# A change to a kernel

A Trainium2 kernel in raw Bass. Each change is traced through the code before it is run; then its result is given, and at the end why.

## The inputs

From the reference program:

~~~python
kernel_name = 'mk_decoder_postln_d2_seqx_r8_8c6f00'
~~~

The reference program's inputs, by name, type and shape:

~~~text
x: float32 [16, 56, 256]
ctx_2048: float32 [16, 1500, 256]
mask_BxS2_ff1: float32 [16, 1500]
mask_1xSxS2_ff0: float32 [1, 56, 1500]
L0_attn_ln_gamma: float32 [256]
L0_attn_ln_beta: float32 [256]
L0_attn_W_in: float32 [768, 256]
L0_attn_b_in: float32 [768]
L0_attn_short_w: float32 [768, 3]
L0_attn_short_b: float32 [768]
L0_attn_k: float32 [256, 512]
L0_attn_conv_bias: float32 [256]
L0_attn_W_out: float32 [256, 256]
L0_attn_b_out: float32 [256]
L0_xattn_Wq: float32 [256, 256]
L0_xattn_bq: float32 [256]
L0_xattn_Wk: float32 [256, 256]
L0_xattn_bk: float32 [256]
L0_xattn_Wv: float32 [256, 256]
L0_xattn_bv: float32 [256]
L0_xattn_Wqf: float32 [64, 16]
L0_xattn_Wkf: float32 [64, 16]
L0_xattn_Wo: float32 [256, 256]
L0_xattn_bo: float32 [256]
L0_ffn_wg: float32 [8, 256]
L0_ffn_w1: float32 [8, 256, 352]
L0_ffn_w2: float32 [8, 176, 256]
L1_attn_w_q: float32 [256, 256]
L1_attn_w_k: float32 [256, 256]
L1_attn_w_v: float32 [256, 256]
L1_attn_w_o: float32 [256, 256]
L1_xattn_Wq: float32 [256, 2048]
L1_xattn_bq: float32 [2048]
L1_xattn_Wk: float32 [256, 512]
L1_xattn_bk: float32 [512]
L1_xattn_Wv: float32 [256, 512]
L1_xattn_bv: float32 [512]
L1_xattn_Wo: float32 [2048, 256]
L1_xattn_qn_w: float32 [128]
L1_xattn_kn_w: float32 [128]
L1_ffn_gate_w: float32 [16, 256]
L1_ffn_w_gate: float32 [16, 176, 256]
L1_ffn_w_up: float32 [16, 176, 256]
L1_ffn_w_down: float32 [16, 256, 176]
~~~

## The kernel

This version passes the check below. Parts that the changes do not touch are left out, as marked.

~~~python
from contextlib import ExitStack
import concourse.bass as bass
from concourse import mybir
F32 = mybir.dt.float32
BF16 = mybir.dt.bfloat16
ALU = mybir.AluOpType
ACT = mybir.ActivationFunctionType
AX = mybir.AxisListType
P = 128
B = 16
S = 56
SP = 64
# ... lines 13 to 19 left out
for _name, _n in (("gamma", 2), ("beta", 2), ("b_in", 6), ("short_w", 18), ("short_b", 6), ("conv_bias", 2),
                  ("filt", 64), ("bq0", 2), ("bk0", 2), ("bq1", 16), ("bk1", 4), ("bv1", 4), ("qn", 1), ("kn", 1)):
# ... lines 22 to 25 left out
    def __init__(self, eng, sem, base=0):
        self.eng, self.sem, self.base, self.n = eng, sem, base, 0
# ... lines 28 to 36 left out
class Env:
# ... lines 38 to 52 left out
        self.ps = ctx.enter_context(nc.psum_tensor("ps", [P, 8, 512], F32))
    def sb(self, ctx, name, shape, dt):
        return ctx.enter_context(self.nc.sbuf_tensor(name, shape, dt))
    def sem(self, name):
        self.stage_sems.append(self.nc.alloc_semaphore(name))
        return self.stage_sems[-1]
# ... lines 59 to 62 left out
    def col(self, name, i=0):
        at = COLS[name] + i
        return self.cols[:, at:at + 1]
# ... lines 66 to 118 left out
def long_conv_layer(env):
    nc, dram, ps = env.nc, env.dram, env.ps
# ... lines 121 to 124 left out
    with ExitStack() as ctx:
# ... lines 126 to 208 left out
        def _(act):
            act.wait_ge(small_loaded, 32)
            for u in range(NT // 2):
                act.wait_ge(pre.t_ready, u + 1)
                for k in range(KD):
                    m = act.activation(env.x_chan[:, k, u * 2 * P:(u + 1) * 2 * P],
                                       ps[:, u % 2, k * 2 * P:(k + 1) * 2 * P], ACT.Identity,
                                       bias=env.col("beta", k), scale=env.col("gamma", k))
                m.then_inc(pre.chan_ready, 1)
            for i in range(2 * NE):
                e, h = i // 2, i % 2
                act.wait_ge(up_ps, i + 1)
                act.activation(up[:, e, 2 * SP + h * HALF:2 * SP + (h + 1) * HALF], ps[:, 2 + i % 6, :],
                               ACT.Identity, bias=env.col("b_in", e)).then_inc(up_ready, 1)
            for n, s in enumerate(order):
                act.activation(diag[:, n, :], env.ident[:, :], ACT.Copy,
                               scale=env.col("filt", TAPS + s % TAPS)).then_inc(diag_ready, 1)
# ... lines 226 to 233 left out
        def _(v):
# ... lines 235 to 239 left out
            def short_conv(e):
                v.wait_ge(up_ready, 2 * e + 2)
                c.link(v.tensor_scalar(tap[:, 0, :], up[:, e, 2 * SP:], env.col("short_w", 3 * e + 2),
                                       env.col("short_b", e), ALU.mult, ALU.add))
                c.link(v.scalar_tensor_tensor(tap[:, 1, :], up[:, e, SP:SP + TOK], env.col("short_w", 3 * e + 1),
                                              tap[:, 0, :], ALU.mult, ALU.add))
                c.link(v.scalar_tensor_tensor(uc[:, e, :], up[:, e, 0:TOK], env.col("short_w", 3 * e),
# ... lines 247 to 253 left out
            c.link(v.tensor_scalar(y[:, 0, :], uc[:, 4, :], env.col("conv_bias", 0), None, ALU.mult))
            for s in order:
                lo, hi = max(s, 0), min(B + s, B)
                c.link(v.scalar_tensor_tensor(shifted(y, 0, 0, lo, hi), shifted(uc, 4, s, lo, hi),
                                              env.col("filt", s % TAPS), shifted(y, 0, 0, lo, hi),
# ... lines 259 to 264 left out
            c.link(v.scalar_tensor_tensor(y[:, 1, :], uc[:, 5, :], env.col("conv_bias", 1), y[:, 1, :],
# ... lines 266 to 279 left out
NS = 1500
TT = 125
NTT = NS // TT
GT = 4
NG = NTT // GT
GN = GT * TT
# ... lines 286 to 289 left out
def context_state(env):
    nc, dram, ps = env.nc, env.dram, env.ps
    with ExitStack() as ctx:
# ... lines 293 to 301 left out
        kh = env.sb(ctx, "kh", [P, NG, 2, GN], BF16)
        kl = env.sb(ctx, "kl", [P, NG, 2, GN], BF16)
# ... lines 304 to 310 left out
        c_loaded = [env.sem(f"cs_c_loaded{g}") for g in range(NG)]
# ... lines 312 to 335 left out
        def _(sp):
# ... lines 337 to 341 left out
            with sp.Fori(0, B) as i:
                for g in range(NG):
                    sp.wait_ge(c_ready, i * NG + g + 1)
                    sp.dma_start(c32[:, :, g * GN:(g + 1) * GN],
                                 dram["ctx_t"][i, :, :, g * GN:(g + 1) * GN]).then_inc(c_loaded[g], 16)
        @block.gpsimd
        def _(pool):
            pool.sem_inc(c_ready, NG)
# ... lines 350 to 355 left out
            with pool.Fori(0, B) as i:
                for g in range(NG):
                    pool.wait_ge(c_hi, i * NG + g + 1)
                    at = slice(g * GN, (g + 1) * GN)
                    pool.tensor_tensor(cl[:, :, at], c32[:, :, at], ch[:, :, at], ALU.subtract).then_inc(c_ready, 1)
        @block.tensor
        def _(pe):
            cs = (ch, cl)
            def keys(i, g):
                pe.wait_ge(c_ready, i * NG + g + 1 + NG)
                for c in range(2):
                    pe.wait_ge(kt_ready, (i * NG + g + 1) * 2 + c - 1)
                    for n, (k, (a, b)) in enumerate((k, ab) for k in range(KD) for ab in THREE):
                        m = pe.matmul(ps[:, c, 0:GN], wk(a, k, c), cs[b][:, k, g * GN:(g + 1) * GN],
# ... lines 370 to 377 left out
            def features(i, t):
                g, j = t // GT, t % GT
                for c in range(2):
                    n = 2 * t + c
                    if j == 0:
                        pe.wait_ge(kt_ready, (i * NG + g + 1) * 2 + c + 1)
                    pe.wait_ge(f_ready, i * 2 * NTT + n + 1)
                    for q, (a, b) in enumerate(THREE):
                        m = pe.matmul(ps[0:TT, 3 + n % 3, :], (kh, kl)[a][:, g, c, j * TT:(j + 1) * TT], wf(b),
# ... lines 387 to 403 left out
            def batch(i, last):
                for t in range(NTT):
                    if t % GT == 0:
                        g = t // GT + 1
                        if g < NG:
# ... lines 409 to 423 left out
        def _(act):
            def keys(i, g):
                for c in range(2):
                    act.wait_ge(kt_ps, (i * NG + g) * 2 + c + 1)
                    act.activation(kh[:, g, c, :], ps[:, c, 0:GN], ACT.Identity,
                                   bias=env.col("bk0", c)).then_inc(kt_hi, 1)
            def context(i, g):
                act.wait_ge(c_loaded[g], 16 * (i + 1))
                at = slice(g * GN, (g + 1) * GN)
                act.activation(ch[:, :, at], c32[:, :, at], ACT.Copy).then_inc(c_hi, 1)
            def batch(i, last):
                for t in range(NTT):
                    if t % GT == 0:
                        g = t // GT + 1
                        if g < NG:
# ... lines 439 to 467 left out
        def _(v):
            def keys(i, g):
                for c in range(2):
                    v.wait_ge(kt_hi, (i * NG + g) * 2 + c + 1)
                    v.scalar_tensor_tensor(kl[:, g, c, :], ps[:, c, 0:GN], env.col("bk0", c), kh[:, g, c, :],
                                           ALU.add, ALU.subtract).then_inc(kt_ready, 1)
            def batch(i, last):
                for t in range(NTT):
                    if t % GT == 0:
                        g = t // GT + 1
                        if g < NG:
# ... lines 479 to 511 left out
def linear_query(env):
    nc, dram, ps = env.nc, env.dram, env.ps
    HALF = TOK // 2
    with ExitStack() as ctx:
# ... lines 516 to 591 left out
        def _(act):
            for i in range(4):
                act.wait_ge(q_ps, i + 1)
                act.activation(qt[:, i // 2, i % 2 * HALF:(i % 2 + 1) * HALF], ps[:, i, :], ACT.Identity,
                               bias=env.col("bq0", i // 2)).then_inc(q_ready, 1)
# ... lines 597 to 624 left out
        env.kvbd = env.sb(ctx, "kvbd", [P, B, NPAIR, KVW], F32)
# ... lines 626 to 629 left out
def experts(env, tag, E, TOPK, renorm, names):
    nc, dram, ps = env.nc, env.dram, env.ps
# ... lines 632 to 634 left out
    N = HB * S
# ... lines 636 to 654 left out
        before = env.sb(ctx, f"{tag}_before", [P, E, E], F32)
        rank = env.sb(ctx, f"{tag}_rank", [P, NT, E], F32)
        wt = env.sb(ctx, f"{tag}_wt", [P, NT, E], F32)
        sem = lambda n: env.sem(f"{tag}_{n}")
# ... lines 659 to 867 left out
def ternary_attention_stage(env):
    nc, dram, ps = env.nc, env.dram, env.ps
# ... lines 870 to 872 left out
    with ExitStack() as ctx:
# ... lines 874 to 892 left out
        sem = lambda n: env.sem(f"ta_{n}")
# ... lines 894 to 931 left out
        def _(pe):
# ... lines 933 to 961 left out
            def weigh(t):
                pe.wait_ge(e_ready, t + 1)
                for g in range(4):
                    if t:
                        pe.wait_ge(p_ready, (t - 1) * 4 + g + 1)
                    for n in range(4):
                        m = pe.transpose(ps[0:S, 2 + g, n * P:(n + 1) * P], sc[:, t % 2, 4 * g + n, :], env.ident[:, :])
                    m.then_inc(p_ps, 1)
                pe.wait_ge(p_ready, 4 * t + 4)
                if t >= 2:
                    pe.wait_ge(o_used, t - 1)
                for h in range(2):
                    for n in range(NH):
                        m = pe.matmul(ps[h * SP:(h + 1) * SP, 6 + t % 2, n * HD:(n + 1) * HD],
                                      pt[:, n, h * SP:(h + 1) * SP], val[0:S, 2 * t + h, n * HD:(n + 1) * HD],
                                      start=(n == 0), stop=(n == NH - 1), skip_group_check=True)
                m.then_inc(o_ps, 1)
            pe.wait_ge(val_ready, B)
            scores(0)
            for t in range(NT):
                if t + 1 < NT:
                    scores(t + 1)
                weigh(t)
# ... lines 985 to 1089 left out
        env.qbuf = env.sb(ctx, "qbuf", [P, B + 1, 2, GH * S], BF16)
# ... lines 1091 to 1093 left out
def grouped_queries(env):
    nc, dram, ps, qbuf = env.nc, env.dram, env.ps, env.qbuf
    HB = B // 2
    N = HB * S
# ... lines 1098 to 1100 left out
    with ExitStack() as ctx:
# ... lines 1102 to 1108 left out
        sq = env.sb(ctx, "gq_sq", [P, 2, N], F32)
# ... lines 1110 to 1113 left out
        sem = lambda n: env.sem(f"gq_{n}")
# ... lines 1115 to 1139 left out
        def _(pe):
            pe.wait_ge(split_ready, 2)
            for j in range(U + 2):
# ... lines 1143 to 1150 left out
                if 0 <= j - 1 < U:
# ... lines 1152 to 1155 left out
                    for t in range(4):
                        m = pe.matmul(ps[0:QT, 3 + i % 2, t:t + 1], sq[:, i % 2, t * QT:(t + 1) * QT],
# ... lines 1158 to 1162 left out
                    if i >= 2:
                        pe.wait_ge(q_done, i - 1)
                    pe.matmul(ps[:, 5 + i % 2, 0:N], env.ones[0:QT, :],
                              dg[:, i % 2, :, :].rearrange("p t q -> p (t q)"), start=True, stop=True).then_inc(rb_ps, 1)
        @block.scalar
        def _(act):
            act.wait_ge(loaded, 16)
            act.activation(wh[:, :, :], w[:, :, :], ACT.Copy).then_inc(w_hi, 1)
            for i in range(U):
                h = i // 2
                act.wait_ge(q_ps, i + 1)
                if i >= 4:
                    act.wait_ge(q_done, i - 3)
                if i >= 2:
                    act.wait_ge(ss_ps, i - 1)
                act.activation(q32[:, i % 4, :], ps[:, i % 3, 0:N], ACT.Identity, bias=env.col("bq1", h))
                act.activation(sq[:, i % 2, :], ps[:, i % 3, 0:N], ACT.Square, bias=env.col("bq1", h)).then_inc(q_copied, 1)
        @block.vector
        def _(v):
            c = Count(v, v_own)
            v.tensor_scalar(coef[:, :], env.col("qn"), env.col("kn"), GD ** -0.5, ALU.mult, ALU.mult)
            c.link(v.tensor_copy(xh[:, :, :], env.x_chan[:, :, :]))
            v.tensor_tensor(xl[:, :, :], env.x_chan[:, :, :], xh[:, :, :], ALU.subtract).then_inc(split_ready, 1)
            v.wait_ge(w_hi, 1)
            v.tensor_tensor(wl[:, :, :], w[:, :, :], wh[:, :, :], ALU.subtract).then_inc(split_ready, 1)
            for j in range(U + 2):
                if j < U:
                    v.wait_ge(ss_ps, j + 1)
                    if j >= 2:
                        v.wait_ge(rs_ready, j - 1)
                    v.tensor_scalar(var[:, j % 2, :], ps[0:QT, 3 + j % 2, 0:4], 1.0 / GD, 1e-6,
                                    ALU.mult, ALU.add).then_inc(var_ready, 1)
                if j >= 2:
                    i = j - 2
                    h, f = i // 2, i % 2
                    v.wait_ge(rb_ps, i + 1)
                    c.link(v.scalar_tensor_tensor(qn[:, i % 2, :], q32[:, i % 4, :], coef[:, 0:1], ps[:, 5 + i % 2, 0:N],
                                                  ALU.mult, ALU.mult))
                    hi, lo = (qbuf[:, 1 + f * HB:1 + (f + 1) * HB, part, h * S:(h + 1) * S] for part in range(2))
                    src = qn[:, i % 2, :].rearrange("p (b s) -> p b s", s=S)
                    c.link(v.tensor_copy(hi, src))
                    v.tensor_tensor(lo, src, hi, ALU.subtract).then_inc(q_done, 1)
                if j < U:
                    v.wait_ge(rs_ready, j + 1)
                    v.tensor_tensor(dg[:, j % 2, :, :], bcast(env.ident[0:QT, 0:QT], 1, 4),
                                    bcast(rs[:, j % 2, :], 2, QT), ALU.mult).then_inc(dg_ready, 1)
def grouped_context(env):
    nc, dram, ps, qbuf = env.nc, env.dram, env.ps, env.qbuf
    CH = 3
    CT = NTT // CH
    BANK = (0, 1, 7)
    with ExitStack() as ctx:
        c32 = env.sb(ctx, "gc_c32", [P, KD, NS], F32)
        ch = env.sb(ctx, "gc_ch", [P, KD, NS], BF16)
        cl = env.sb(ctx, "gc_cl", [P, KD, NS], BF16)
        wh = env.sb(ctx, "gc_wh", [P, 2, KD, GKV * GD], BF16)
        wl = env.sb(ctx, "gc_wl", [P, 2, KD, GKV * GD], BF16)
        mask = env.sb(ctx, "gc_mask", [TT, NTT, S], F32)
        kh = env.sb(ctx, "gc_kh", [P, 2, NS], BF16)
        kl = env.sb(ctx, "gc_kl", [P, 2, NS], BF16)
        vb = env.sb(ctx, "gc_vb", [TT, GKV, NTT, VW], BF16)
        s = env.sb(ctx, "gc_s", [TT, 2, NTT, QN], F32)
        ph = env.sb(ctx, "gc_ph", [TT, 2, NTT, QN], BF16)
        pl = env.sb(ctx, "gc_pl", [TT, 2, NTT, QN], BF16)
        kvar = env.sb(ctx, "gc_kvar", [TT, 2, NTT], F32)
        rk = env.sb(ctx, "gc_rk", [TT, 2, NTT], F32)
        mt = env.sb(ctx, "gc_mt", [HQ, 2], F32)
        dg = env.sb(ctx, "gc_dg", [HQ, 2, HQ], F32)
        ro = env.sb(ctx, "gc_ro", [HQ, 2], F32)
        orow = env.sb(ctx, "gc_orow", [HQ, 2, GD], F32)
        sql = env.sb(ctx, "gc_sql", [P, NS], BF16)
        one16 = env.sb(ctx, "gc_one16", [P, 1], BF16)
        sqh = env.z[:, 4:, :].rearrange("p t d -> p (t d)")[:, 0:NS // 2].bitcast(BF16)
        sq = env.x_chan[:, :, :].rearrange("p k n -> p (k n)")[:, 0:NS]
        m4 = env.z[0:TT, 0:4, :].rearrange("p t d -> p (t d)")[:, 0:GT * QN].rearrange("p (t q) -> p t q", q=QN)
        sem = lambda n: env.sem(f"gc_{n}")
        w_loaded, w_hi, w_ready = sem("w_loaded"), sem("w_hi"), sem("w_ready")
        ones_ready = sem("ones_ready")
        c_loaded = [sem(f"c_loaded{g}") for g in range(NG)]
        c_hi = sem("c_hi")
# ... lines 1243 to 1248 stand in the diff
        var_ready = sem("var_ready")
        rk_ready = sem("rk_ready")
        v_ps, v_hi, v_ready = sem("v_ps"), sem("v_hi"), sem("v_ready")
        s_ps = sem("s_ps")
        s_used = sem("s_used")
        v_own = sem("v_own")
        mx_ready = sem("mx_ready")
        mt_ps = sem("mt_ps")
        dg_ready = sem("dg_ready")
        mb_ps = sem("mb_ps")
        d_ready = sem("d_ready")
        e_ready = sem("e_ready")
        p_hi, p_ready = sem("p_hi"), sem("p_ready")
        pv_ps = sem("pv_ps")
        ro_ready = sem("ro_ready")
        o_ready = sem("o_ready")
        ot_ps, ot_ready = sem("ot_ps"), sem("ot_ready")
        block = ctx.enter_context(nc.Block())
        def run(step):
            step(None, None, (0, 0))
            step(None, (0, 0), (0, 1))
            def batch(b, last):
                unit = lambda n: (b + n // GKV, n % GKV) if n < GKV or not last else None
                for k in range(GKV):
                    step(unit(k), unit(k + 1), unit(k + 2))
            return batch
        def units(eng, step):
            batch = run(step)
            with eng.Fori(0, B - 1) as b:
                batch(b, False)
            batch(B - 1, True)
        def number(unit):
            return unit[0] * GKV + unit[1]
        def renews(unit):
            if unit is None or unit[1] < GKV - 1 or (isinstance(unit[0], int) and unit[0] == B - 1):
                return None
            return unit[0] + 1
        @block.sync
        def _(sp):
            for n, name in enumerate(("wk1", "wv1")):
                sp.dma_start(c32[:, :, n * 512:(n + 1) * 512],
                             dram[name].rearrange("(k p) e -> p k e", p=P)).then_inc(w_loaded, 16)
            sp.dma_start(mask[:, :, :], dram["mask_t"]).then_inc(w_loaded, 16)
            sp.wait_ge(w_ready, 2)
            with sp.Fori(0, B) as b:
                for g in range(NG):
                    sp.wait_ge(c_ready, b * NG + g + 1)
                    sp.dma_start(c32[:, :, g * GN:(g + 1) * GN],
                                 dram["ctx_t"][b, :, :, g * GN:(g + 1) * GN]).then_inc(c_loaded[g], 16)
        def group(g):
            return slice(g * GN, (g + 1) * GN)
        @block.gpsimd
        def _(pool):
            pool.sem_inc(c_ready, NG)
            pool.memset(one16[:, :], 1.0)
            pool.memset(vb[:, :, :, 128:130], 1.0).then_inc(ones_ready, 1)
            pool.wait_ge(w_hi, 2)
            for n in range(2):
                pool.tensor_tensor(wl[:, n, :, :], c32[:, :, n * 512:(n + 1) * 512], wh[:, n, :, :],
                                   ALU.subtract).then_inc(w_ready, 1)
            def context(b, g):
                pool.wait_ge(c_hi, b * NG + g + 1)
                pool.tensor_tensor(cl[:, :, group(g)], c32[:, :, group(g)], ch[:, :, group(g)],
                                   ALU.subtract).then_inc(c_ready, 1)
            def low(unit, n):
                at = slice(n * CT, (n + 1) * CT)
                pool.wait_ge(p_hi, number(unit) * CH + n + 1)
                h = unit[1] % 2
                pool.tensor_tensor(pl[:, h, at, :], s[:, h, at, :], ph[:, h, at, :], ALU.subtract).then_inc(p_ready, 1)
            def step(w, s_, p):
                if renews(s_) is not None:
                    context(renews(s_), 1)
# ... lines 1321 to 1327 stand in the diff
                    pool.tensor_tensor(rk[:, p[1] % 2, :], kvar[:, p[1] % 2, :], env.minus_half[0:TT, 0:NTT],
                                       ALU.pow).then_inc(rk_ready, 1)
                if s_:
                    for n in range(CH):
                        low(s_, n)
                if renews(p) is not None:
                    context(renews(p), 0)
            for g in range(NG):
                context(0, g)
            units(pool, step)
        @block.tensor
        def _(pe):
            cs = (ch, cl)
            def keys(p, g):
                b, k = p
                if k == 0:
                    pe.wait_ge(c_ready, b * NG + g + 1 + NG)
                pe.wait_ge(v_ready, number(p) * NG + g + 1)
                for n, (c, (p1, p2)) in enumerate((c, ab) for c in range(KD) for ab in THREE):
                    m = pe.matmul(ps[:, BANK[g], 0:GN], (wh, wl)[p1][:, 0, c, k * GD:(k + 1) * GD],
                                  cs[p2][:, c, group(g)], start=(n == 0), stop=(n == 5))
                m.then_inc(k_ps, 1)
            def squares(p, g):
                pe.wait_ge(sq_ready, number(p) * NG + g + 1)
                for t in range(g * GT, (g + 1) * GT):
                    for part in (sqh, sql):
                        m = pe.matmul(ps[0:TT, 4, QN + t:QN + t + 1], part[:, t * TT:(t + 1) * TT], one16[:, :],
                                      start=(part is sqh), stop=(part is sql))
                if g == NG - 1:
                    m.then_inc(ss_ps, 1)
            def values(p, g):
                pe.wait_ge(k_ready, number(p) * NG + g + 1)
                for t in range(GT):
                    at = slice((g * GT + t) * TT, (g * GT + t + 1) * TT)
                    for n, (c, (p1, p2)) in enumerate((c, ab) for c in range(KD) for ab in THREE):
                        m = pe.matmul(ps[0:TT, BANK[g], t * GD:(t + 1) * GD], cs[p1][:, c, at],
                                      (wh, wl)[p2][:, 1, c, p[1] * GD:(p[1] + 1) * GD],
                                      start=(n == 0), stop=(n == 5))
                m.then_inc(v_ps, 1)
            def scores(unit, g):
                b, k = unit
                u = number(unit)
                if g == 0:
                    pe.wait_ge(k_ready, (u + 1) * NG)
                for t in range(g * GT, (g + 1) * GT):
                    if t % 2 == 0:
                        pe.wait_ge(s_used, u * (NTT // 2) + t // 2 + 1)
                    o = t % 2 * QN
                    for n, (p1, p2) in enumerate(THREE):
                        m = pe.matmul(ps[0:TT, 2 + t // 2 % 2, o:o + QN], (kh, kl)[p1][:, k % 2, t * TT:(t + 1) * TT],
                                      qbuf[:, b + 1, p2, k * QN:(k + 1) * QN], start=(n == 0), stop=(n == 2))
                    if t % 2:
                        m.then_inc(s_ps, 1)
            def weigh(w, n):
                k, u = w[1], number(w)
                if n == 0:
                    pe.wait_ge(v_ready, (u + 2) * NG)
                    pe.wait_ge(o_ready, u + 1)
                pe.wait_ge(p_ready, u * CH + n + 1)
                for t in range(n * CT, (n + 1) * CT):
                    for f in range(2):
                        for i, (p, lo, cols) in enumerate(((ph, 0, 129), (ph, 130, 128), (pl, 0, 129))):
                            m = pe.matmul(ps[0:HQ, 6, f * 130:f * 130 + cols], p[:, k % 2, t, f * HQ:(f + 1) * HQ],
                                          vb[:, k, t, lo:lo + cols], start=(t == 0 and f == 0 and i == 0),
                                          stop=(t == NTT - 1), skip_group_check=True)
                if n == CH - 1:
                    m.then_inc(pv_ps, 1)
            def maxima(unit):
                u = number(unit)
                pe.wait_ge(mx_ready, u + 1)
                if not (isinstance(u, int) and u == 0):
                    pe.wait_ge(d_ready, u * CH)
                for f in range(2):
                    m = pe.transpose(ps[0:HQ, 5, f * TT:(f + 1) * TT], m4[:, 0, f * HQ:(f + 1) * HQ],
                                     env.ident[0:TT, 0:TT])
                m.then_inc(mt_ps, 1)
            def spread(unit):
                pe.wait_ge(dg_ready, number(unit) + 1)
                pe.matmul(ps[0:TT, 5, 2 * TT:2 * TT + QN], env.ones[0:HQ, 0:TT],
                          dg[:, :, :].rearrange("p f q -> p (f q)"), start=True, stop=True).then_inc(mb_ps, 1)
            def turn(w, p):
                u = number(w)
                pe.wait_ge(o_ready, u + 2)
                if p:
                    pe.wait_ge(var_ready, number(p) + 1)
                for f in range(2):
                    m = pe.transpose(ps[:, 4, f * HQ:(f + 1) * HQ], orow[:, f, :], env.ident[0:HQ, 0:HQ])
                m.then_inc(ot_ps, 1)
            def step(w, s_, p):
                if s_:
                    scores(s_, 0)
                    scores(s_, 1)
                    values(s_, 1)
                    scores(s_, 2)
                if p:
                    keys(p, 0)
                if s_:
                    values(s_, 2)
                if p:
                    keys(p, 1)
                    if w:
# ... lines 1429 to 1449 stand in the diff
                if w:
                    if not p:
                        pe.wait_ge(ot_ready, number(w) + 1)
                    turn(w, p)
            pe.wait_ge(w_ready, 2)
            pe.wait_ge(ones_ready, 1)
            units(pe, step)
        @block.scalar
        def _(act):
            act.sem_inc(ot_ready, 1)
            act.sem_inc(o_ready, 1)
            act.wait_ge(w_loaded, 48)
            for n in range(2):
                act.activation(wh[:, n, :, :], c32[:, :, n * 512:(n + 1) * 512], ACT.Copy).then_inc(w_hi, 1)
            def context(b, g):
                act.wait_ge(c_loaded[g], 16 * (b + 1))
# ... lines 1466 to 1474 stand in the diff
                               ps[0:TT, BANK[g], :].rearrange("p (t d) -> p t d", t=GT), ACT.Copy).then_inc(v_hi, 1)
            def exps(unit, n):
                at = slice(n * CT, (n + 1) * CT)
                act.wait_ge(d_ready, number(unit) * CH + n + 1)
                act.activation(s[:, unit[1] % 2, at, :], s[:, unit[1] % 2, at, :], ACT.Exp).then_inc(e_ready, 1)
            def high(unit, n):
                at = slice(n * CT, (n + 1) * CT)
                act.wait_ge(e_ready, number(unit) * CH + n + 1)
                act.activation(ph[:, unit[1] % 2, at, :], s[:, unit[1] % 2, at, :], ACT.Copy).then_inc(p_hi, 1)
            def step(w, s_, p):
                def rest(g):
                    if s_:
                        values(s_, g)
                        if renews(s_) is not None:
                            context(renews(s_), g)
                rest(1)
                if p:
                    keys(p, 0)
                rest(2)
                if p:
                    keys(p, 1)
                    keys(p, 2)
                if s_:
                    for n in range(CH - 1):
                        exps(s_, n)
                        high(s_, n)
                if w:
                    act.wait_ge(pv_ps, number(w) + 1)
                    act.wait_ge(ro_ready, number(w) + 1)
                    for f in range(2):
                        m = act.activation(orow[:, f, :], ps[0:HQ, 6, f * 130:f * 130 + GD], ACT.Copy,
                                           scale=ro[:, f:f + 1])
                    m.then_inc(o_ready, 1)
                if s_:
                    exps(s_, CH - 1)
                    high(s_, CH - 1)
                if p:
                    values(p, 0)
                    if renews(p) is not None:
                        context(renews(p), 0)
                if w:
                    b, k = w
                    act.wait_ge(ot_ps, number(w) + 1)
                    act.activation(qbuf[:, b, :, :].rearrange("p a n -> p (a n)").bitcast(F32)[:, k * QN:(k + 1) * QN],
                                   ps[:, 4, 0:QN], ACT.Identity, bias=env.col("bv1", k)).then_inc(ot_ready, 1)
            for g in range(NG):
                context(0, g)
            act.wait_ge(ones_ready, 1)
            units(act, step)
        @block.vector
        def _(v):
            v.sem_inc(s_used, 2)
            v.sem_inc(v_ready, NG)
            OWN = 4
            def keys(p, g):
                v.wait_ge(k_hi, number(p) * NG + g + 1)
                v.scalar_tensor_tensor(kl[:, p[1] % 2, group(g)], ps[:, BANK[g], 0:GN], env.col("bk1", p[1]),
                                       kh[:, p[1] % 2, group(g)], ALU.add, ALU.subtract).then_inc(k_ready, 1)
            def variance(p):
                v.wait_ge(ss_ps, number(p) + 1)
                v.tensor_scalar(kvar[:, p[1] % 2, :], ps[0:TT, 4, QN:QN + NTT], 1.0 / GD, 1e-6,
                                ALU.mult, ALU.add).then_inc(var_ready, 1)
            def values(p, g):
                v.wait_ge(v_hi, number(p) * NG + g + 1)
                at = slice(g * GT, (g + 1) * GT)
                v.tensor_tensor(vb[:, p[1], at, 130:VW], ps[0:TT, BANK[g], :].rearrange("p (t d) -> p t d", t=GT),
                                vb[:, p[1], at, 0:GD], ALU.subtract).then_inc(v_ready, 1)
            def scaled(unit, g):
                k, u = unit[1], number(unit)
                if g == 0:
                    v.wait_ge(rk_ready, u + 1)
                for t in range(g * GT, (g + 1) * GT):
                    if t % 2 == 0:
                        v.wait_ge(s_ps, u * (NTT // 2) + t // 2 + 1)
                    o = t % 2 * QN
                    m = v.scalar_tensor_tensor(s[:, k % 2, t, :].rearrange("p (a q) -> p a q", q=S),
                                               ps[0:TT, 2 + t // 2 % 2, o:o + QN].rearrange("p (a q) -> p a q", q=S),
                                               rk[:, k % 2, t:t + 1], bcast(mask[:, t, :], 1, GR), ALU.mult, ALU.add)
                    if t % 2:
                        m.then_inc(s_used, 1)
            def first_tiles(unit):
                k, u = unit[1], number(unit)
# ... lines 1557 to 1560 left out
            def tree(unit, c):
                k, u = unit[1], number(unit)
# ... lines 1563 to 1567 left out
            def peaks(unit, c):
                v.wait_ge(mt_ps, number(unit) + 1)
# ... lines 1570 to 1573 left out
            def difference(unit, n):
                at = slice(n * CT, (n + 1) * CT)
                v.wait_ge(mb_ps, number(unit) + 1)
                v.tensor_tensor(s[:, unit[1] % 2, at, :], s[:, unit[1] % 2, at, :],
                                bcast(ps[0:TT, 5, 2 * TT:2 * TT + QN], 1, CT), ALU.subtract).then_inc(d_ready, 1)
            def step(w, s_, p):
# ... lines 1580 to 1600 left out
                if w:
                    v.wait_ge(pv_ps, number(w) + 1)
# ... lines 1603 to 1606 left out
    nc, dram, ps = env.nc, env.dram, env.ps
# ... lines 1608 to 1613 left out
        sem = lambda n: env.sem(f"go_{n}")
# ... lines 1615 to 1663 left out
        env = Env(nc, ctx, dram, out)
# ... lines 1665 to 1668 left out
def _layouts(i):
# ... lines 1670 to 1684 left out
    NS = 1500
# ... lines 1686 to 1732 left out
~~~

## The check

Each version is built for the chip and then run in the instruction-level simulator with its race detector on. The run must end, and the outputs must be finite and agree with the reference within bounds. A version can fail by a data race, a semaphore race, a deadlock, NaN or inf, wrong values, a read of memory that it has not written, or a refusal by the build. The simulator fills memory that was never written with NaN and refuses most reads of bytes that still belong to an earlier tile. The race detector takes semaphore waits and drains, with what follows from them, as order. Queue order serves between TensorE's matmuls and transposes, except in the row-tile case below; on another engine it does not order a compute instruction's write after an earlier compute instruction's read, whatever the distance. It also counts as data races, when nothing orders them, two engines on one PSUM bank and 32-partition quadrant, reads included; two matmuls from different row tiles of one tiling mode into one bank and quadrant; and two Pool instructions in which different Q7 cores both read or both write the same 16 partitions, the cores being counted from each operand's start partition. A wait on an engine's compute instruction covers its earlier compute instructions. Most reads of SBUF or PSUM bytes last written under another tensor's name are refused, padding included.

## Change 1, to the kernel above

~~~diff
--- before.py
+++ after.py
@@ -1243,6 +1243,7 @@
         c_ready = sem("c_ready")
         k_ps = sem("k_ps")
         k_hi = sem("k_hi")
+        sq_hi = sem("sq_hi")
         sq_ready = sem("sq_ready")
         k_ready = sem("k_ready")
         ss_ps = sem("ss_ps")
@@ -1321,7 +1322,7 @@
                     context(renews(s_), 2)
                 if p:
                     for g in range(NG):
-                        pool.wait_ge(k_hi, number(p) * NG + g + 1)
+                        pool.wait_ge(sq_hi, number(p) * NG + g + 1)
                         pool.tensor_tensor(sql[:, group(g)], sq[:, group(g)], sqh[:, group(g)],
                                            ALU.subtract).then_inc(sq_ready, 1)
                     pool.wait_ge(var_ready, number(p) + 1)
@@ -1429,21 +1430,22 @@
                         pe.wait_ge(ot_ready, number(w) + 1)
                     if s_:
                         pe.wait_ge(var_ready, number(p))
-                    squares(p, 0)
                 if s_:
                     maxima(s_)
                 if p:
+                    squares(p, 0)
                     keys(p, 2)
                 if s_:
                     spread(s_)
+                if w:
+                    weigh(w, 0)
                 if p:
                     squares(p, 1)
                 if w:
-                    weigh(w, 0)
+                    weigh(w, 1)
                 if p:
                     squares(p, 2)
                 if w:
-                    weigh(w, 1)
                     weigh(w, 2)
                 if p:
                     values(p, 0)
@@ -1466,9 +1468,11 @@
                 act.activation(ch[:, :, group(g)], c32[:, :, group(g)], ACT.Copy).then_inc(c_hi, 1)
             def keys(p, g):
                 act.wait_ge(k_ps, number(p) * NG + g + 1)
-                act.activation(kh[:, p[1] % 2, group(g)], ps[:, BANK[g], 0:GN], ACT.Identity, bias=env.col("bk1", p[1]))
                 act.activation(sqh[:, group(g)], ps[:, BANK[g], 0:GN], ACT.Square, bias=env.col("bk1", p[1]))
-                act.activation(sq[:, group(g)], ps[:, BANK[g], 0:GN], ACT.Square, bias=env.col("bk1", p[1])).then_inc(k_hi, 1)
+                act.activation(sq[:, group(g)], ps[:, BANK[g], 0:GN], ACT.Square,
+                               bias=env.col("bk1", p[1])).then_inc(sq_hi, 1)
+                act.activation(kh[:, p[1] % 2, group(g)], ps[:, BANK[g], 0:GN], ACT.Identity,
+                               bias=env.col("bk1", p[1])).then_inc(k_hi, 1)
             def values(p, g):
                 act.wait_ge(v_ps, number(p) * NG + g + 1)
                 act.activation(vb[:, p[1], g * GT:(g + 1) * GT, 0:GD],
~~~

### Trace

1. The hunks, all in `grouped_context`.
- Hunk 1 adds semaphore `sq_hi`.
- Hunk 2 makes the Pool subtraction into `sql` wait on `sq_hi` in place of `k_hi`; it touches `sq`, `sqh`, `sql`, `sq_ready`.
- Hunk 3 reorders TensorE: `squares(p, 0)` moves after `maxima(s_)`, `weigh(w, 0)` moves before `squares(p, 1)`, `weigh(w, 1)` before `squares(p, 2)`. Banks 4, 5, 6.
- Hunk 4 reorders ScalarE `keys`: `sqh`, then `sq` with `sq_hi`, then `kh` with `k_hi`. It reads banks `BANK` = (0, 1, 7).

2. Counts. `NTT` = 12, `NG` = 3. `sq_hi` rises once per `keys(p, g)` call, from ScalarE alone, exactly as `k_hi` does. Pool waits for `number(p) * NG + g + 1`: unit 0 needs 1, 2, 3; unit 5 needs 16, 17, 18; the last unit needs the final three increments. One increment meets each value. One more semaphore is small growth; the stage total cannot be formed.

3. Does Pool read `sqh` and `sq` too early? `sq_hi` sits on the `sq` write, which follows the `sqh` write, and a wait covers earlier instructions of that engine. Pool touches no PSUM and no `kh`, so the earlier signal loses nothing it needs.

4. Bank `BANK[g]` and `kh`. VectorE `keys` waits on `k_hi`, which is still on the last of the three ScalarE reads of the bank, now the `kh` write. `kl` therefore sees `kh`, and the two engines do not overlap on the bank. TensorE `values` rewrites it after `pe.wait_ge(k_ready, number(p) * NG + g + 1)`, which follows `k_hi`.

5. Reuse of `sq`, `sqh`, `sql`, which have no parity slot. ScalarE `keys(p, g)` waits on `k_ps`. TensorE issues `keys(p, ·)` after the previous step's `squares(·, 0..2)`, each of which waited on `sq_ready`. So Pool's reads of unit p−1 precede `k_ps`, and the matmul reads of `sqh` and `sql` are earlier TensorE instructions covered by `k_ps`. Pool's new `sql` write follows `sq_hi`, hence `k_ps`.

6. Did the old Pool chain carry an order on `kh`? Before, `k_hi` → `sq_ready` → `squares` ordered TensorE after the `kh` write. `scores` holds its own `pe.wait_ge(k_ready, (u + 1) * NG)`. The `kh` slot overwritten by unit p was last read by `scores` of unit p−2 a step earlier, before `k_ps`.

7. Bank 4. `squares` writes columns `QN + t`; ScalarE reads `0:QN` after `ot_ps`; VectorE `variance` reads after `ss_ps`. The waits on `ot_ready` and `var_ready` stay ahead of `maxima`, so `squares(p, 0)` still follows them. `ss_ps` remains on `squares(p, 2)`, and `turn` keeps `pe.wait_ge(var_ready, number(p) + 1)`. Each `sqh`/`sql` pair is a closed group of two adjacent matmuls. The bank 6 group has its single `start` in `weigh(w, 0)`, and the interleaved matmuls write bank 4 only, so its written-bits survive.

8. Can `maxima(s_)` before `squares(p, 0)` block? It waits on `mx_ready` and `d_ready`. The order of the VectorE `step` is left out. Nothing lies between the two swapped calls, and `squares(p, 0)` increments nothing, since `ss_ps` needs `g == NG - 1`. No engine can observe the swap. Its own wait, `sq_ready`, is merely taken later.

9. Can `weigh(w, 0)` before `squares(p, 1)` block? `squares(p, 1)` also signals nothing, so this swap is equally invisible.

10. `weigh(w, 1)` now precedes `squares(p, 2)`, which increments `ss_ps`. Does `weigh(w, 1)` depend on `ss_ps` of unit p? It waits on `p_ready` ≥ `u * CH + 2`, with p = u + 2. Pool issues `low(s_, n)` for unit u in the previous step, after `var_ready` for unit u + 1, whose `ss_ps` came in that previous step. With u = 0, `p_ready` = 2 comes from `step(None, (0, 0), (0, 1))` and needs `ss_ps` = 2; the delayed increment is number 3. With u = 5 it needs `ss_ps` = 7 while number 8 is delayed. `weigh(w, 0)` already stood before `squares(p, 2)`, so its `v_ready` and `o_ready` waits are not newly placed against `ss_ps`. No cycle forms.

11. Edge steps. `step(None, None, (0, 0))` gives `keys` 0 and 1, `squares` 0, `keys` 2, `squares` 1 and 2; each `squares(p, g)` follows its `keys(p, g)`. With p absent in the last steps, `weigh` 0, 1, 2 are each still issued once under `if w`, so `pv_ps` counts as before.

12. Forecast. The instructions, operands and accumulation order per output are unchanged, so values should match. No race or cycle was found. The riskiest new access is Pool's read of `sq` and `sqh` while ScalarE still writes `kh`; it is closed by `pool.wait_ge(sq_hi, number(p) * NG + g + 1)`, with `k_hi` still guarding the bank for VectorE. The version is expected to pass.

Verdict before the run: it passes the check (chance of passing: 90 in 100).

### Result

The version passed the check.

## Why change 1 passed

A near version failed with a data race:

~~~text
PsumBankConflict: PSUM bank conflict (core 0): DVE READ(ps) and the earlier Activation READ(ps) both use PSUM bank 0, partitions 0-31, and nothing orders them: the earlier instruction is Activation instruction #1033 and engine DVE is only synchronized with Activation instructions through #1031.
Prior Instruction I-9038 : ACT Activation out=[dt.float32@x_chan_set:[[2048, 128], [1, 500]]] in=[dt.float32@ps_set:[[4096, 128], [1, 500]], dt.float32@cols_set+120:[[130, 128], [1, 1]], 1, 0] func=ActivationFunctionType.Square  update:S[gc_sq_hi]++1
[cut]
~~~

From that version to this one:

~~~diff
--- before.py
+++ after.py
@@ -1469,9 +1469,9 @@
             def keys(p, g):
                 act.wait_ge(k_ps, number(p) * NG + g + 1)
-                act.activation(kh[:, p[1] % 2, group(g)], ps[:, BANK[g], 0:GN], ACT.Identity,
-                               bias=env.col("bk1", p[1])).then_inc(k_hi, 1)
                 act.activation(sqh[:, group(g)], ps[:, BANK[g], 0:GN], ACT.Square, bias=env.col("bk1", p[1]))
                 act.activation(sq[:, group(g)], ps[:, BANK[g], 0:GN], ACT.Square,
                                bias=env.col("bk1", p[1])).then_inc(sq_hi, 1)
+                act.activation(kh[:, p[1] % 2, group(g)], ps[:, BANK[g], 0:GN], ACT.Identity,
+                               bias=env.col("bk1", p[1])).then_inc(k_hi, 1)
             def values(p, g):
                 act.wait_ge(v_ps, number(p) * NG + g + 1)
~~~

The weakest place was the key bank `BANK[g]`, which ScalarE reads three times in `keys` and VectorE reads once for `kl`. VectorE's only guard in `keys` is `v.wait_ge(k_hi, number(p) * NG + g + 1)`. The check counts two engines on one PSUM bank and quadrant as a race, reads included, and the Trainium skill, "PSUM — Partial Sum Buffer", states the same: ScalarE and VectorE reads collide there. So `k_hi` must cover the last ScalarE read of the bank. This version puts the `kh` write last with `.then_inc(k_hi, 1)`, which covers both `Square` reads.

The near version issued `kh` with `k_hi` first. VectorE was then synchronized only through #1031, likely the `kh` write, while #1033 (I-9038, the `Square` into `sq`, stored under `x_chan`, updating `gc_sq_hi`) still read bank 0, which is `BANK[0]`. The printed message does not name the DVE instruction; it is likely the `kl` `scalar_tensor_tensor`. In the original kernel `k_hi` sat on the `sq` activation, also the last of the three.

Pool may use the earlier `sq_hi` because it reads only `sq` and `sqh` in SBUF. A run on the chip: not run.

The trace in hindsight. Step 4 decided it: `k_hi` stays on the last of the three ScalarE reads of `BANK[g]`, which is the order the near version broke. Step 12 kept it as a second guard and ranked Pool's read as riskier; the near run points to the bank.

One sentence of step 8 is too strong: "No engine can observe the swap." `maxima` increments `mt_ps`, which VectorE waits on in `peaks`; before the change that signal also covered `squares(p, 0)` and its `sq_ready` wait, and now it does not. The passing run shows that nothing relied on it.

Step 8 noted that the VectorE `step` order is left out and closed without it, since `squares(p, 0)` increments nothing. Step 2 could not form the semaphore total; the build accepted the added `sq_hi`. The run ending settles, for the simulator, the cycle questions of steps 8 to 10.

To carry over. When one engine's several reads of a PSUM bank are reordered or given a second semaphore, check that what another engine waits on before touching that bank still covers the last of those reads, as an increment on that read or on a later compute instruction of that engine does. An earlier signal suits a consumer that reads SBUF results already written and does not touch that bank.
